# A change to a kernel

A Trainium2 kernel in Tile. Each change is traced through the code before it is run; then its result is given, and at the end why.

## The inputs

From the reference program:

~~~python
kernel_name = 'mk_prb_d2_jaxref_r8_9703f1'
~~~

The reference program's inputs, by name, type and shape:

~~~text
L0_attn_x: float32 [4, 256, 512]
L0_attn_Wq_d: float32 [512, 12]
L0_attn_bq_d: float32 [12]
L0_attn_W_qk: float32 [12, 128]
L0_attn_b_qk: float32 [128]
L0_attn_Wkv_d: float32 [512, 4]
L0_attn_bkv_d: float32 [4]
L0_attn_Wv_u: float32 [4, 512]
L0_attn_bv_u: float32 [512]
L0_attn_Wo: float32 [512, 512]
L0_attn_bo: float32 [512]
L0_ffn_W_gate: float16 [1792, 512]
L0_ffn_W_up: float16 [1792, 512]
L0_ffn_W_down: float16 [512, 1792]
L1_attn_in_proj_w: float32 [512, 2048]
L1_attn_conv_w: float32 [1024, 4]
L1_attn_conv_b: float32 [1024]
L1_attn_x_proj_w: float32 [64, 1024]
L1_attn_dt_proj_w: float32 [1024, 32]
L1_attn_dt_bias: float32 [1024]
L1_attn_A_log: float32 [1024, 16]
L1_attn_D_param: float32 [1024]
L1_attn_out_proj_w: float32 [512, 1024]
L1_attn_dt_ln_w: float32 [32]
L1_attn_B_ln_w: float32 [16]
L1_attn_C_ln_w: float32 [16]
L1_ffn_base_W: float32 [512, 512]
L1_ffn_router_W: float32 [8, 512]
L1_ffn_lora_A: float32 [8, 512, 16]
L1_ffn_lora_B: float32 [8, 16, 512]
~~~

## The kernel

This version passes the check below.

~~~python
from contextlib import ExitStack
import concourse.bass as bass
import concourse.tile as tile
from concourse import mybir
from concourse._compat import with_exitstack
F16 = mybir.dt.float16
F32 = mybir.dt.float32
F32R = mybir.dt.float32r
AF = mybir.ActivationFunctionType
ALU = mybir.AluOpType
AX = mybir.AxisListType
PSUM = bass.MemoryType.PSUM
DRAM = bass.MemoryType.DRAM
P = 128
B, S, D = 4, 256, 512
T = B * S
NTB = T // P
HC = D // P
NH, KVL, QL = 32, 4, 12
M = 1792
MC = M // P
DIN, NST, KC, RK = 1024, 16, 4, 32
DC = DIN // P
NE, LR = 8, 16
NG = 4
LN_EPS = 1e-5
RMS_EPS = 1e-6
C_ID, C_REP, C_MK, C_MQ, C_REV, C_BLK, C_END = 0, 128, 256, 260, 264, 280, 344
V_CW, V_CB, V_DB, V_AL, V_D, V_END = 0, 4, 5, 6, 22, 23
@with_exitstack
def block_kernel(
    ctx: ExitStack,
    tc: tile.TileContext,
    x_d: bass.AP,
    cst_d: bass.AP,
    wlat_d: bass.AP,
    wqk_d: bass.AP,
    blat_d: bass.AP,
    wvt_d: bass.AP,
    wo_d: bass.AP,
    bo_d: bass.AP,
    wgu_d: bass.AP,
    wd_d: bass.AP,
    inx_d: bass.AP,
    inz_d: bass.AP,
    vec_d: bass.AP,
    xp_d: bass.AP,
    dtw_d: bass.AP,
    lnw_d: bass.AP,
    ow_d: bass.AP,
    base_d: bass.AP,
    rl_d: bass.AP,
    lb_d: bass.AP,
    out_d: bass.AP,
):
    nc = tc.nc
    mm = nc.tensor.matmul
    ctx.enter_context(tc.manual_schedule())
    keep = ctx.enter_context(tc.tile_pool(name="keep", bufs=1))
    x = keep.tile([P, NTB, D], F32, name="x")
    cst = keep.tile([P, C_END], F32, name="cst")
    def load_block(tb, eng):
        eng.dma_start(x[:, tb, :], x_d[tb * P : (tb + 1) * P, :])
    load_block(0, nc.scalar)
    nc.sync.dma_start(cst, cst_d)
    load_block(1, nc.sync)
    load_block(2, nc.scalar)
    load_block(3, nc.sync)
    ident = cst[:, C_ID : C_ID + P]
    rep = cst[:, C_REP : C_REP + P]
    eps = keep.tile([P, 2], F32, name="eps")
    nc.vector.memset(eps[:, 0:1], LN_EPS)
    nc.vector.memset(eps[:, 1:2], RMS_EPS)
    l0 = ctx.enter_context(ExitStack())
    psmm = ctx.enter_context(tc.tile_pool(name="psmm", bufs=3, space=PSUM))
    ps0 = ExitStack()
    pssc = ps0.enter_context(tc.tile_pool(name="pssc", bufs=2, space=PSUM))
    psav = ps0.enter_context(tc.tile_pool(name="psav", bufs=1, space=PSUM))
    att = ExitStack()
    ap1 = att.enter_context(tc.tile_pool(name="att", bufs=1, side="right"))
    wlat = ap1.tile([P, HC, QL + P], F32, name="wlat")
    nc.sync.dma_start(wlat, wlat_d)
    wqk = ap1.tile([QL, 1 + 2 * P], F32, name="wqk")
    nc.sync.dma_start(wqk, wqk_d)
    blat = ap1.tile([P, 3], F32, name="blat")
    nc.sync.dma_start(blat, blat_d)
    mat = l0.enter_context(tc.tile_pool(name="mat", bufs=1))
    m_att = mat.tile([P, 2, D], F32, name="m_att")
    fold = ExitStack()
    make = fold.enter_context(tc.tile_pool(name="fold", bufs=1))
    wvt = make.tile([P, 4, P], F32, name="wvt")
    nc.scalar.dma_start(wvt, wvt_d)
    wo = make.tile([P, 4, D], F32, name="wo")
    nc.scalar.dma_start(wo, wo_d)
    bo = make.tile([1, D + P], F32, name="bo")
    nc.sync.dma_start(bo, bo_d)
    for tb in range(4, NTB):
        load_block(tb, nc.scalar if tb % 2 == 0 else nc.sync)
    idh = ident.rearrange("p (g h r) -> p g h r", g=4, h=4)
    zq = make.tile([P, 4, 4 + P], F32, name="zq")
    nc.gpsimd.memset(zq, 0.0)
    zs = make.tile([40, 4, P], F32, name="zs")
    nc.gpsimd.memset(zs, 0.0)
    zz = make.tile([40, S], F32, name="zz")
    nc.gpsimd.memset(zz, 0.0)
    selq = ap1.tile([P, 4, 4 + P], F32R, name="selq")
    selk = ap1.tile([40, 4, P], F32R, name="selk")
    ks = ap1.tile([40, S], F32R, name="ks")
    mask = ap1.tile([P, 8], F32, name="mask")
    zk = ap1.tile([P, NTB, 56], F32, name="zk")
    nc.gpsimd.memset(zk, 0.0)
    mpl2 = []
    for i in range(2):
        t = ap1.tile([P, 2, 4, 32], F32, name=f"mpl{i}")
        nc.gpsimd.memset(t, 0.0)
        mpl2.append(t)
    def selections():
        zh = zq[:, :, 4:].rearrange("p g (h r) -> p g h r", h=4)
        for r in (0, 8):
            nc.gpsimd.tensor_copy(zh[:, :, :, r : r + 4], idh[:, :, :, 0:4])
        nc.gpsimd.tensor_copy(selq, zq)
        for h4 in range(4):
            for k in range(2):
                nc.gpsimd.tensor_copy(
                    zs[32 * k : 32 * k + 8, h4, 32 * h4 + 8 * k : 32 * h4 + 8 * k + 8].rearrange(
                        "p (a r) -> p a r", a=2
                    ),
                    ident[32 * k : 32 * k + 8, 32 * k : 32 * k + 4].unsqueeze(1)
                    .to_broadcast([8, 2, 4]),
                )
            nc.gpsimd.tensor_copy(
                zs[0:8, h4, 32 * h4 + 16 : 32 * h4 + 24], ident[0:8, 4:5].to_broadcast([8, 8])
            )
        nc.gpsimd.tensor_copy(selk, zs)
        nc.gpsimd.tensor_copy(ks, zz)
    def masks():
        nc.vector.tensor_reduce(
            mask, ident.rearrange("p (h r) -> p r h", h=4)[:, 16:24, :], AX.X, ALU.add
        )
        nc.vector.tensor_scalar_mul(mask, mask, -1.0)
    def fold_att():
        for hf in range(2):
            pm = psmm.tile([P, D], F32, tag="mm", name="pm")
            for c in range(2):
                mm(pm, lhsT=wvt[:, 2 * hf + c, :], rhs=wo[:, 2 * hf + c, :],
                   start=(c == 0), stop=(c == 1 and hf == 1))
            if hf == 0:
                mm(pm, lhsT=bo[:, D : D + P], rhs=bo[:, 0:D], start=False, stop=True)
            nc.vector.tensor_copy(m_att[:, hf, :], pm)
    tok = {}
    def ln_begin(th):
        tok[th] = (
            ap1.tile([P, HC, 512], F32, tag="pe", name="xnT", bufs=2),
            tuple(ffn.tile([P, HC, 512], F32R, tag=f"x{n}", name=f"x{n}") for n in ("hi", "lo")),
            ap1.tile([P, 4, 2], F32, tag="ln_mv", name="mv"),
            ap1.tile([P, 4], F32, tag="ln_rs", name="rs"),
        )
    def ln_stats(th, i):
        mv = tok[th][2]
        st = ap1.tile([P, 6], F32, tag="ln_st", name="st", bufs=2)
        nc.vector.bn_stats(st, x[:, 4 * th + i, :])
        nc.vector.bn_aggr(mv[:, i, :], st)
    def ln_root(th, i, n):
        mv, rs = tok[th][2:]
        nc.scalar.activation(rs[:, i : i + n], mv[:, i : i + n, 1], AF.Sqrt, bias=eps[:, 0:1])
    def ln_scale(th, i, n):
        mv, rs = tok[th][2:]
        nc.vector.reciprocal(rs[:, i : i + n], rs[:, i : i + n])
        for k in range(i, i + n):
            xn = ap1.tile([P, D], F32, tag="ln_xn", name="xn", bufs=2)
            nc.vector.tensor_scalar(
                xn, x[:, 4 * th + k, :], mv[:, k, 0:1], rs[:, k : k + 1], ALU.subtract, ALU.mult
            )
            tok[th, k] = xn
    def ln_turn(th, i):
        xnT, (hi, lo) = tok[th][:2]
        pt = psmm.tile([P, HC, P], F32, tag="mm", name="pt")
        for hc in range(HC):
            nc.tensor.transpose(pt[:, hc, :], tok[th, i][:, hc * P : (hc + 1) * P], ident)
        w = slice(i * P, (i + 1) * P)
        nc.scalar.copy(hi[:, :, w], pt)
        nc.vector.tensor_tensor(lo[:, :, w], pt, hi[:, :, w].bitcast(F32), ALU.subtract)
        nc.scalar.copy(xnT[:, :, w], pt)
    qs, kms = {}, {}
    def latents(b):
        xnT = tok[b // 2][0][:, :, b % 2 * S : (b % 2 + 1) * S]
        pl = psmm.tile([P, 2, S], F32, tag="mm", name="pl")
        for hc in range(HC):
            mm(pl[:8, 0, :], lhsT=wlat[:, hc, QL : QL + 8], rhs=xnT[:, hc, :],
               start=(hc == 0), stop=(hc == HC - 1))
        kT = ap1.tile([8, S], F32, tag="kT", name="kT")
        nc.scalar.activation(kT, pl[:8, 0, :], AF.Identity, bias=blat[0:8, 2:3])
        nc.scalar.copy(ks[0:8, :], kT)
        nc.vector.tensor_tensor(ks[32:40, :], kT, ks[0:8, :].bitcast(F32), ALU.subtract)
        yield
        pc = psmm.tile([P, 2, S], F32, tag="mm", name="pc")
        for hc in range(HC):
            mm(pc[:QL, 0, :], lhsT=wlat[:, hc, 0:QL], rhs=xnT[:, hc, :],
               start=(hc == 0), stop=(hc == HC - 1))
        cq = ap1.tile([P, 512], F32, tag="rd", name="cq")[:QL, 0:S]
        nc.scalar.activation(cq, pc[:QL, 0, :], AF.Identity, bias=wqk[:, 0:1])
        yield
        km = ap1.tile([P, 4, S], F32R, tag="km", name="km", bufs=2)
        for h in range(2):
            p = psmm.tile([P, 2, S], F32, tag="mm", name="pkm")
            for i in range(2):
                mm(p[:, i, :], lhsT=selk[:, 2 * h + i, :], rhs=ks, start=True, stop=True)
            (nc.scalar.copy if h else nc.vector.tensor_copy)(km[:, 2 * h : 2 * h + 2, :], p)
        kms[b] = km
        yield
        pq = psmm.tile([P, 2, S], F32, tag="mm", name="pq")
        q8 = ap1.tile([P, 2, S], F32, tag="q8", name="q8")
        for hf in range(2):
            mm(pq[:, hf, :], lhsT=wqk[:, 1 + hf * P : 1 + (hf + 1) * P], rhs=cq,
               start=True, stop=True)
        for hf in range(2):
            nc.vector.tensor_scalar(
                q8[:, hf, :], pq[:, hf, :], blat[:, hf : hf + 1], 1.0 / KVL**0.5,
                ALU.add, ALU.mult,
            )
        part = [ap1.tile([P, 2, S], F32R, tag=f"q{n}", name=f"q{n}") for n in ("hi", "lo")]
        nc.scalar.copy(part[0], q8)
        nc.vector.tensor_tensor(part[1], q8, part[0].bitcast(F32), ALU.subtract)
        yield
        pz = psmm.tile([P, 2, 8], F32, tag="mm", name="pz")
        for i in range(2):
            nc.tensor.transpose(pz[:, i, :], kT[:, i * P : (i + 1) * P], ident[0:8, 0:8])
        nc.vector.tensor_copy(zk[:, 2 * b : 2 * b + 2, 24:32], pz)
        yield
        qg = ap1.tile([P, 4, 2, S], F32R, tag="qg", name="qg", bufs=2)
        qs[b] = qg
        for gq in range(4):
            p = psmm.tile([P, 2, S], F32, tag="mm", name="pqg")
            for hf in range(2):
                for k in range(2):
                    mm(p[:, hf, :], lhsT=selq[:, gq, 4 - 4 * k : 4 - 4 * k + P],
                       rhs=part[k][:, hf, :], start=(k == 0), stop=(k == 1))
            (nc.scalar.copy if gq % 2 else nc.vector.tensor_copy)(qg[:, gq], p)
            yield
    def scores_max(b, j):
        gq, hf, qb = j // 4, j // 2 % 2, j % 2
        sc = pssc.tile([P, 2, 512], F32, tag="sc", name="sc")
        for hp in range(2):
            mm(sc[:, hp, :], lhsT=qs[b][:, gq, hf, qb * P : (qb + 1) * P],
               rhs=kms[b][:, 2 * hp : 2 * hp + 2, :], start=True, stop=True)
        nc.vector.tensor_reduce(
            mpl2[b % 2][:, qb, :, 16 + 2 * gq + hf].rearrange("p (a i) -> p a i", a=2),
            sc.rearrange("p a (i k) -> p a i k", i=2), AX.X, ALU.max,
        )
    def put_max(b):
        pm = psmm.tile([P, S], F32, tag="mm", name="pmT")
        for qb in range(2):
            nc.tensor.transpose(
                pm[:, qb * P : (qb + 1) * P], mpl2[b % 2][:, qb].rearrange("p h r -> p (h r)"),
                ident,
            )
        for gq in range(4):
            for hf in range(2):
                g = 2 * gq + hf
                q = qs[b][:, gq, hf, :]
                nc.vector.scalar_tensor_tensor(
                    q, pm, mask[:, g : g + 1], q.bitcast(F32), ALU.mult, ALU.add
                )
    avs, pes = {}, {}
    def attend(b, k, t):
        c, h4 = k // 4, k % 4
        if t == 0:
            pes[b, k] = ap1.tile([P, 4, 512], F32, tag="pe", name="pe", bufs=2)
        sc = pssc.tile([P, 2, 512], F32, tag="sc", name="scT")
        for j in range(2):
            mm(sc[:, j, :], lhsT=kms[b][:, h4, c * P : (c + 1) * P], rhs=qs[b][:, 2 * t + j],
               start=True, stop=True)
        nc.scalar.activation(pes[b, k][:, 2 * t : 2 * t + 2, :], sc, AF.Exp)
    def weigh(b, k):
        c, h4 = k // 4, k % 4
        if k == 0:
            avs[b] = psav.tile([P, 2, S], F32, tag="av", name="av")
        for gq in range(4):
            mm(avs[b][32 * gq : 32 * gq + 32].rearrange("p a b -> p (a b)"),
               lhsT=zk[:, 2 * b + c, 24 - 8 * h4 : 56 - 8 * h4], rhs=pes[b, k][:, gq, :],
               start=(c == 0 and h4 == 0), stop=(c == 1 and h4 == 3))
    def normalize(b, ff):
        o8 = ap1.tile([P, 2, S], F32, tag="q8", name="o8")
        nc.scalar.copy(o8, avs[b])
        go(ff, 4)
        pd = psmm.tile([P, 2, S], F32, tag="mm", name="pden")
        mm(pd.rearrange("p a b -> p (a b)"), lhsT=rep, rhs=o8.rearrange("p a b -> p (a b)"),
           start=True, stop=True)
        rd = ap1.tile([P, 2, S], F32, tag="rd", name="rd")
        nc.vector.reciprocal(rd, pd)
        nc.vector.tensor_tensor(
            o8ns[b // 2][:, :, (b % 2) * S : (b % 2 + 1) * S], o8, rd, ALU.mult
        )
    o8ns, hids, wgus = {}, {}, {}
    NW = 2 * MC
    def load_w(i):
        if i < 2 * NW:
            t = ffn.tile([P, HC, P], F32R, tag="wgu", name="wgu", bufs=5)
            nc.gpsimd.dma_start(t, wgu_d[i % NW // 2, :, i % 2])
            wgus[i] = t
    def gate_up(th):
        hi, lo = hids[th]
        xs = tok[th][1]
        for m in range(MC):
            for k in range(2):
                i = th * NW + 2 * m + k
                load_w(i + 4)
                if th == 0 and k == 0 and m % 2 == 1:
                    nc.gpsimd.dma_start(wd[:, m - 1 : m + 1, :], wd_d[:, m - 1 : m + 1, :])
                ps = psmm.tile([P, 512], F32, tag="mm", name="pg" if k == 0 else "pu")
                for hc in range(HC):
                    for j in range(2):
                        mm(ps, lhsT=wgus[i][:, hc, :], rhs=xs[j][:, hc, :],
                           start=(hc == 0 and j == 0), stop=(hc == HC - 1 and j == 1))
                    if hc < HC - 1:
                        yield
                if k == 0:
                    g = ffn.tile([P, 512], F32, tag="g", name="g", bufs=2)
                    nc.scalar.activation(g, ps, AF.Silu)
                else:
                    nc.vector.tensor_tensor(g, g, ps, ALU.mult)
                    nc.gpsimd.tensor_copy(hi[:, m, :], g)
                    nc.vector.tensor_tensor(lo[:, m, :], g, hi[:, m, :].bitcast(F32), ALU.subtract)
                yield
    def down(th, i):
        tb = 4 * th + i
        po = psmm.tile([P, D], F32, tag="mm", name="po")
        for hf in range(2):
            mm(po, lhsT=o8ns[th][:, hf, i * P : (i + 1) * P], rhs=m_att[:, hf, :],
               start=(hf == 0), stop=False)
        yield
        for m in range(MC):
            for j in range(2):
                mm(po, lhsT=hids[th][j][:, m, i * P : (i + 1) * P], rhs=wd[:, m, :],
                   start=False, stop=(m == MC - 1 and j == 1))
            if m < MC - 1:
                yield
        nc.vector.tensor_tensor(x[:, tb, :], x[:, tb, :], po, ALU.add)
        yield
    def go(gen, n=1000):
        for _ in range(n):
            if next(gen, 1) == 1:
                break
    def hidden(th):
        o8ns[th] = hid.tile([P, 2, 512], F32, tag="o8n", name="o8n")
        hids[th] = tuple(
            hid.tile([P, MC, 512], F32R, tag=f"h{n}", name=f"h{n}") for n in ("hi", "lo")
        )
    def attention(b, ff, after):
        put_max(b)
        go(ff, 8)
        for k in range(8):
            attend(b, k, 0)
            go(ff, 1 if after else 2)
            attend(b, k, 1)
            go(ff, 1)
            if after:
                scores_max(b + 1, 2 * k)
            if k:
                weigh(b, k - 1)
            if after:
                scores_max(b + 1, 2 * k + 1)
            go(ff, 2)
        go(ff, 2)
        weigh(b, 7)
        go(ff, 1)
        normalize(b, ff)
    ffn = att.enter_context(tc.tile_pool(name="ffn", bufs=1, side="right"))
    for i in range(4):
        load_w(i)
    ln_begin(0)
    selections()
    for i in range(4):
        ln_stats(0, i)
        ln_root(0, i, 1)
        ln_scale(0, i, 1)
        ln_turn(0, i)
        if i == 1:
            first = latents(0)
            go(first, 2)
    masks()
    fold_att()
    fold.close()
    hid = l0.enter_context(tc.tile_pool(name="hid", bufs=1))
    wd = hid.tile([P, MC, D], F32R, name="wd")
    hidden(0)
    ff = gate_up(0)
    for _ in range(7):
        go(first, 1)
        go(ff, 1)
    second = latents(1)
    for j in range(16):
        scores_max(0, j)
        go(ff, 1)
        if j % 2 == 1:
            go(second, 1)
    go(second)
    attention(0, ff, True)
    attention(1, ff, False)
    go(ff)
    ff = (0 for i in range(4) for _ in down(0, i))
    ln_begin(1)
    for i in range(4):
        ln_stats(1, i)
    ln_root(1, 0, 4)
    go(ff, 6)
    for h in range(2):
        ln_scale(1, 2 * h, 2)
        go(ff, 2)
        for i in (2 * h, 2 * h + 1):
            ln_turn(1, i)
            go(ff, 2)
    first, second = latents(2), latents(3)
    for _ in range(9):
        go(first, 1)
        go(ff, 1)
    for j in range(16):
        scores_max(2, j)
        go(ff, 2)
        if j % 2 == 1:
            go(second, 1)
    go(second)
    go(ff)
    hidden(1)
    ff = gate_up(1)
    attention(2, ff, True)
    attention(3, ff, False)
    go(ff)
    att.close()
    ps0.close()
    w1 = ctx.enter_context(tc.tile_pool(name="w1", bufs=1, side="right"))
    psx = ctx.enter_context(tc.tile_pool(name="psx", bufs=1, space=PSUM))
    psy = ctx.enter_context(tc.tile_pool(name="psy", bufs=2, space=PSUM))
    scr = ctx.enter_context(tc.tile_pool(name="scr", bufs=2, space=DRAM))
    HALF = DC // 2
    NP = DC // 2
    NU = NST // NG
    PER = DC * NU
    xns, xcs, nrms, bcs, sts, dts, szs, rows = {}, {}, {}, {}, {}, {}, {}, {}
    live = {}
    def weights(d, c0):
        t = w1.tile([P, 2, HC, P], F32, tag="w_in", name="w_in", bufs=3)
        nc.sync.dma_start(t, d[:, c0 : c0 + 2])
        return t
    w_of = {}
    w_of["x", 0, 0] = weights(inx_d, 0)
    vec = w1.tile([P, DC, V_END], F32, name="vec")
    nc.sync.dma_start(vec, vec_d)
    w_of["x", 0, 1] = weights(inx_d, 2)
    xpw = w1.tile([P, DC, 64], F32, name="xpw")
    nc.sync.dma_start(xpw, xp_d)
    lnw = w1.tile([64, 1], F32, name="lnw")
    nc.sync.dma_start(lnw, lnw_d)
    dtw = w1.tile([RK, DIN], F32, name="dtw")
    nc.sync.dma_start(dtw, dtw_d)
    w_of["x", 0, 2] = weights(inx_d, 4)
    aneg = w1.tile([P, DC, NST], F32, name="aneg")
    dgs = w1.tile([P, DC, P], F32, name="dgs")
    pads = []
    for i in range(2):
        t = w1.tile([P, 2, KC - 1 + S], F32, name=f"pad{i}")
        nc.gpsimd.memset(t[:, :, 0 : KC - 1], 0.0)
        pads.append(t)
    def exp_set():
        nc.scalar.preload_act_table_set("natural_log_exp_and_others")
    def norm_stats(b):
        mv = w1.tile([P, 2, 2], F32, tag="mv1", name="mv1", bufs=2)
        for i in range(2):
            st = w1.tile([P, 6], F32, tag="st1", name="st1", bufs=2)
            nc.vector.bn_stats(st, x[:, 2 * b + i, :])
            nc.vector.bn_aggr(mv[:, i, :], st)
        rs = w1.tile([P, 2], F32, tag="rsn", name="rsn", bufs=2)
        nc.scalar.activation(rs, mv[:, :, 1], AF.Sqrt, bias=eps[:, 0:1])
        exp_set()
        live["ln", b] = mv, rs
    def norm_scale(b):
        mv, rs = live["ln", b]
        nc.vector.reciprocal(rs, rs)
        out = []
        for i in range(2):
            t = w1.tile([P, D], F32, tag="xnt", name="xnt", bufs=2)
            nc.vector.tensor_scalar(
                t, x[:, 2 * b + i, :], mv[:, i, 0:1], rs[:, i : i + 1], ALU.subtract, ALU.mult
            )
            out.append(t)
        live["xnt", b] = out
    def norm_turn(b, i):
        pt = psmm.tile([P, HC, P], F32, tag="mm", name="pt")
        for hc in range(HC):
            nc.tensor.transpose(pt[:, hc, :], live["xnt", b][i][:, hc * P : (hc + 1) * P], ident)
        live["pt", b, i] = pt
    def norm_copy(b, i):
        if i == 0:
            xns[b] = w1.tile([P, HC, S], F32, tag="xn1T", name="xn1T", bufs=2)
        nc.scalar.copy(xns[b][:, :, i * P : (i + 1) * P], live["pt", b, i])
    def px_mm(b, p, i):
        if i == 0:
            live["px", b, p] = psmm.tile([P, 2, S], F32, tag="mm", name="px")
        w, px = w_of["x", b, p], live["px", b, p]
        for hc in range(HC):
            mm(px[:, i, :], lhsT=w[:, i, hc, :], rhs=xns[b][:, hc, :],
               start=(hc == 0), stop=(hc == HC - 1))
    def conv_in(b, p):
        px = live["px", b, p]
        nc.scalar.copy(pads[p % 2][:, :, KC - 1 :], px)
        for i in range(2):
            v = vec[:, 2 * p + i, :]
            nc.scalar.activation(px[:, i, :], px[:, i, :], AF.Identity, bias=v[:, V_CB : V_CB + 1],
                                 scale=v[:, V_CW + KC - 1 : V_CW + KC])
    def conv_taps(b, p):
        if p == 0:
            xcs[b] = w1.tile([P, DC, S], F32, tag="xc", name="xc", bufs=2)
        px = live["px", b, p]
        for k in range(KC - 1):
            for i in range(2):
                nc.vector.scalar_tensor_tensor(
                    px[:, i, :] if k < KC - 2 else xcs[b][:, 2 * p + i, :],
                    pads[p % 2][:, i, k : k + S],
                    vec[:, 2 * p + i, V_CW + k : V_CW + k + 1],
                    px[:, i, :], ALU.mult, ALU.add,
                )
    def conv_silu(b, z=None):
        nc.scalar.activation(xcs[b], xcs[b], AF.Silu)
        if z is not None:
            gate_silu(*z)
        else:
            exp_set()
    def pp_mm(b, h):
        if h == 0:
            live["pp"] = psmm.tile([P, 2, S], F32, tag="mm", name="pp")
        for c in range(h * HALF, (h + 1) * HALF):
            mm(live["pp"][:64, 0, :], lhsT=xpw[:, c, :], rhs=xcs[b][:, c, :],
               start=(c == 0), stop=(c == DC - 1))
    def pp_square(b):
        pp = live["pp"]
        sq = w1.tile([64, S], F32, tag="sq", name="sq")
        nc.scalar.activation(sq, pp[:64, 0, :], AF.Square)
        mm(pp[:64, 1, :], lhsT=cst[:64, C_BLK : C_BLK + 64], rhs=sq, start=True, stop=True)
        live["rs"] = w1.tile([64, S], F32, tag="sq", name="rs1")
        nc.scalar.activation(live["rs"], pp[:64, 1, :], AF.Sqrt, bias=eps[:64, 1:2])
        exp_set()
    def pp_norm(b):
        rs = live["rs"]
        nc.vector.reciprocal(rs, rs)
        nrms[b] = w1.tile([64, S], F32, tag="nrm", name="nrm")
        nc.vector.scalar_tensor_tensor(
            nrms[b], live["pp"][:64, 0, :], lnw[:, 0:1], rs, ALU.mult, ALU.mult
        )
        bcs[b] = scr.tile([2 * NST, S], F32, tag="bc", name="bc")
        nc.sync.dma_start(bcs[b], nrms[b][RK:, :])
    def row(b, g, k, pool):
        t = pool.tile([P, NG, S], F32, tag=f"bc{g}{k}", name=f"bc{g}{k}")
        r0 = k * NST + g * NG
        nc.sync.dma_start(t, bcs[b][r0 : r0 + NG, :].partition_broadcast(P))
        rows[b, g, k] = t
    def step_in(b, h, q):
        if q == 0:
            dts[b, h] = w1.tile([P, HALF, S], F32, tag="dt", name="dt", bufs=2)
            live["u"] = w1.tile([P, HALF, S], F32, tag="u", name="u")
        pd = psmm.tile([P, 2, S], F32, tag="mm", name="pdt")
        for i in range(2):
            c = h * HALF + 2 * q + i
            mm(pd[:, i, :], lhsT=dtw[:, c * P : (c + 1) * P], rhs=nrms[b][0:RK, :],
               start=True, stop=True)
        for i in range(2):
            j = 2 * q + i
            db = vec[:, h * HALF + j, V_DB : V_DB + 1]
            nc.scalar.activation(live["u"][:, j, :], pd[:, i, :], AF.Abs, bias=db)
            nc.scalar.activation(dts[b, h][:, j, :], pd[:, i, :], AF.Relu, bias=db)
    def step_exp(b, h):
        u = live["u"]
        nc.scalar.activation(u, u, AF.Exp, scale=-1.0)
        live["lw"] = w1.tile([P, HALF, S], F32, tag="lw", name="lw")
        nc.scalar.activation(live["lw"], u, AF.Ln, bias=1.0)
    def step_one(b, h):
        live["e"] = w1.tile([P, HALF, S], F32, tag="e", name="e")
        nc.vector.tensor_scalar(live["e"], live["u"], 1.0, -1.0, ALU.add, ALU.add)
    def step_out(b, h, q, k):
        s = slice(2 * q, 2 * q + 2)
        e, dt = live["e"][:, s, :], dts[b, h][:, s, :]
        if k == 0:
            nc.gpsimd.tensor_tensor(e, live["u"][:, s, :], e, ALU.subtract)
        elif k == 1:
            nc.gpsimd.tensor_tensor(e, e, live["lw"][:, s, :], ALU.add)
        else:
            nc.gpsimd.tensor_tensor(dt, dt, e, ALU.add)
    def step_x(b, p):
        du = psx.tile([P, 2, S], F32, tag="du", name="du")
        q = 2 * (p % (NP // 2))
        nc.vector.tensor_tensor(
            du, dts[b, p // (NP // 2)][:, q : q + 2, :], xcs[b][:, 2 * p : 2 * p + 2, :], ALU.mult
        )
        live["du", b, p] = du
    def pz_mm(b, p, i):
        if i == 0:
            live["pz", b, p] = psmm.tile([P, 2, S], F32, tag="mm", name="pz1")
        w, pz = w_of["z", b, p], live["pz", b, p]
        for hc in range(HC):
            mm(pz[:, i, :], lhsT=w[:, i, hc, :], rhs=xns[b][:, hc, :],
               start=(hc == 0), stop=(hc == HC - 1))
    def gate_silu(b, h):
        for q in range(2):
            p = h * (NP // 2) + q
            szs[b, p] = act.tile([P, 2, S], F32, tag="sz", name="sz", bufs=4)
            nc.scalar.activation(szs[b, p], live["pz", b, p], AF.Silu)
        exp_set()
    def decays(u):
        b, c, g = u // PER, u % PER // NU, u % NU
        da = decay[u % len(decay)]
        for n in range(NG):
            k = g * NG + n
            nc.scalar.activation(da[:, n, 1:], dts[b, c // HALF][:, c % HALF, 1:], AF.Exp,
                                 scale=aneg[:, c, k : k + 1])
    def scan(u):
        b, c, g = u // PER, u % PER // NU, u % NU
        da = decay[u % len(decay)]
        du = live["du", b, c // 2][:, c % 2, :]
        bx = psx.tile([P, NG, S], F32, tag="bx", name="bx")
        nc.vector.tensor_tensor(
            bx, rows[b, g, 0], du.unsqueeze(1).to_broadcast([P, NG, S]), ALU.mult
        )
        h = act.tile([P, NG, S], F32, tag="h", name="h", bufs=2)
        nc.vector.tensor_tensor_scan(
            h.rearrange("p n t -> p (n t)"), da.rearrange("p n t -> p (n t)"),
            bx.rearrange("p n t -> p (n t)"), 0.0, ALU.mult, ALU.add,
        )
        hc = act.tile([P, NG, S], F32, tag="hc", name="hc", bufs=3)
        nc.gpsimd.tensor_tensor(hc, h, rows[b, g, 1], ALU.mult)
        live["hc", u] = hc
    def states_sum(u):
        b, c, g = u // PER, u % PER // NU, u % NU
        if g == 0:
            live["y", b, c] = psy.tile([P, 2, S], F32, tag="y", name="y")
        y, hc = live["y", b, c], live.pop(("hc", u))
        for j in range(2):
            mm(y, lhsT=ident, rhs=hc[:, 2 * j : 2 * j + 2, :],
               start=(g == 0 and j == 0), stop=(g == NU - 1 and j == 1))
        if g == 0:
            mm(y[:, 0, :], lhsT=dgs[:, c, :], rhs=xcs[b][:, c, :], start=False, stop=False)
    def fold_sum(b, c):
        ys = act.tile([P, S], F32, tag="ys", name="ys")
        nc.scalar.copy(ys, live["y", b, c][:, 1, :])
        live["ys", b, c] = ys
    def close_chunk(b, c):
        y = psx.tile([P, NG, S], F32, tag="bx", name="yw")[:, 0, :]
        nc.vector.tensor_tensor(y, live.pop(("y", b, c))[:, 0, :], live.pop(("ys", b, c)), ALU.add)
        nc.vector.tensor_tensor(xcs[b][:, c, :], y, szs[b, c // 2][:, c % 2, :], ALU.mult)
    def router(b, i):
        if i == 0:
            live["ml"] = act.tile([P, 2, NE + P], F32, tag="ml", name="ml")
        pr = psmm.tile([P, NE + P], F32, tag="mm", name="pr")
        for hc in range(HC):
            mm(pr, lhsT=xns[b][:, hc, i * P : (i + 1) * P], rhs=rl[:, hc, :],
               start=(hc == 0), stop=(hc == HC - 1))
        nc.scalar.copy(live["ml"][:, i, :], pr)
    m1 = w1.tile([P, 2], F32, name="m1")
    b2 = w1.tile([P, 2], F32, name="b2")
    ex = w1.tile([P, 2, NE], F32, name="ex")
    sel2 = w1.tile([P, 2, NE], F32, name="sel2")
    rev = cst[:, C_REV : C_REV + 2 * NE].rearrange("p (i e) -> p i e", e=NE)
    def over(v):
        return v.unsqueeze(2).to_broadcast([P, 2, NE])
    def first_of(out, tmp, val, top):
        nc.vector.tensor_reduce(top, val, AX.X, ALU.max)
        nc.vector.tensor_tensor(tmp, val, over(top), ALU.is_equal)
        nc.vector.tensor_tensor(tmp, tmp, rev, ALU.mult)
        nc.vector.tensor_reduce(m1, tmp, AX.X, ALU.max)
        nc.vector.tensor_tensor(out, tmp, over(m1), ALU.is_equal)
    def route_exp(b):
        lg = live["ml"][:, :, 0:NE]
        nc.vector.tensor_reduce(m1, lg, AX.X, ALU.max)
        nc.vector.tensor_tensor(ex, lg, over(m1), ALU.subtract)
        nc.scalar.activation(ex, ex, AF.Exp)
    def route(b):
        w = psx.tile([P, NG, S], F32, tag="bx", name="w")
        m2 = w[:, 0, 0:2]
        sel, best, tmp = (
            w[:, k, 0 : 2 * NE].rearrange("p (i e) -> p i e", e=NE) for k in (1, 2, 3)
        )
        first_of(sel, sel, ex, m2)
        nc.vector.scalar_tensor_tensor(best, sel, -4.0, ex, ALU.mult, ALU.add)
        first_of(sel2, tmp, best, b2)
        nc.vector.tensor_tensor(sel, sel, sel2, ALU.add)
        nc.vector.tensor_tensor(sel, sel, ex, ALU.mult)
        nc.vector.tensor_tensor(m2, m2, b2, ALU.add)
        nc.vector.reciprocal(b2, m2)
        nc.vector.scalar_tensor_tensor(sel, sel, 2.0, over(b2), ALU.mult, ALU.mult)
        mid = act.tile([P, 2, NE, LR], F32, tag="mid", name="mid")
        for i in range(2):
            nc.vector.tensor_tensor(
                mid[:, i], live["ml"][:, i, NE:].rearrange("p (e r) -> p e r", r=LR),
                sel[:, i, :].unsqueeze(2).to_broadcast([P, NE, LR]), ALU.mult,
            )
        live["mid"] = mid
    def expert_turn(b):
        pt = psmm.tile([P, S], F32, tag="mm", name="pt1")
        for i in range(2):
            nc.tensor.transpose(
                pt[:, i * P : (i + 1) * P], live["mid"][:, i].rearrange("p e r -> p (e r)"), ident
            )
        live["mt"] = act.tile([P, S], F32, tag="mt", name="mt")
        nc.scalar.copy(live["mt"], pt)
    def dense(b, i, k):
        if k == 0:
            live["po", i] = psmm.tile([P, D], F32, tag="mm", name="po1")
        po = live["po", i]
        for hc in (2 * k, 2 * k + 1):
            mm(po, lhsT=xns[b][:, hc, i * P : (i + 1) * P], rhs=bw[:, hc, :],
               start=(hc == 0), stop=False)
    def expert_out(b, i):
        mm(live["po", i], lhsT=live["mt"][:, i * P : (i + 1) * P], rhs=lb, start=False, stop=True)
    def add_x(b, i):
        tb = 2 * b + i
        nc.vector.tensor_tensor(x[:, tb, :], x[:, tb, :], live["po", i], ALU.add)
    def out_mm(b, i, c):
        if c == 0:
            live["yo", i] = psmm.tile([P, D], F32, tag="mm", name="po2")
        mm(live["yo", i], lhsT=xcs[b][:, c, i * P : (i + 1) * P], rhs=ow[:, c, :],
           start=(c == 0), stop=(c == DC - 1))
    def out_x(b, i):
        tb = 2 * b + i
        nc.vector.tensor_tensor(x[:, tb, :], x[:, tb, :], live["yo", i], ALU.add)
        nc.sync.dma_start(out_d[tb * P : (tb + 1) * P, :], x[:, tb, :])
    def load_x(b, p):
        w_of["x", b, p] = weights(inx_d, 2 * p)
    def load_z(b, p):
        w_of["z", b, p] = weights(inz_d, 2 * p)
    norm_stats(0)
    go(down(1, 0))
    norm_scale(0)
    nc.scalar.activation(aneg, vec[:, :, V_AL : V_AL + NST], AF.Exp)
    for i in range(2):
        norm_turn(0, i)
        norm_copy(0, i)
    nc.vector.tensor_scalar_mul(aneg, aneg, -1.0)
    for c in range(DC):
        nc.gpsimd.tensor_scalar(
            dgs[:, c, :], ident, vec[:, c, V_D : V_D + 1], 1.0, ALU.mult, ALU.mult
        )
    for p in range(NP):
        for i in range(2):
            px_mm(0, p, i)
        conv_in(0, p)
        conv_taps(0, p)
        if p == 0:
            load_x(0, 3)
        elif p < 3:
            load_z(0, p - 1)
    conv_silu(0)
    go(down(1, 1))
    pp_mm(0, 0)
    pp_mm(0, 1)
    pp_square(0)
    pp_norm(0)
    go(down(1, 2))
    for q in range(2):
        step_in(0, 0, q)
    step_exp(0, 0)
    step_one(0, 0)
    for q in range(2):
        for k in range(3):
            step_out(0, 0, q, k)
    row(0, 0, 0, w1)
    row(0, 0, 1, w1)
    go(down(1, 3))
    l0.close()
    act = ctx.enter_context(tc.tile_pool(name="act", bufs=1))
    decay = []
    for i in range(3):
        t = act.tile([P, NG, S], F32, name=f"decay{i}")
        nc.gpsimd.memset(t[:, :, 0:1], 0.0)
        decay.append(t)
    for g in range(1, NU):
        for k in range(2):
            row(0, g, k, act)
    bw = act.tile([P, HC, D], F32, name="bw")
    rl = act.tile([P, HC, NE + P], F32, name="rl")
    lb = act.tile([P, D], F32, name="lb")
    ow = act.tile([P, DC, D], F32, name="ow")
    for p in range(2):
        for i in range(2):
            pz_mm(0, p, i)
    nc.sync.dma_start(rl, rl_d)
    nc.sync.dma_start(bw, base_d)
    nc.sync.dma_start(lb, lb_d)
    nc.sync.dma_start(ow, ow_d)
    gate_silu(0, 0)
    step_x(0, 0)
    at = {}
    def put(b, s, f, *a):
        at.setdefault(b * PER + s, []).append((f, a))
    for b in range(B):
        nxt = b + 1
        if b:
            for i in range(2):
                for c in range(DC):
                    put(b, 4 * i + c // 2, out_mm, b - 1, i, c)
                put(b, 4 * i + 5, out_x, b - 1, i)
        put(b, 1, step_in, b, 1, 0)
        put(b, 2, step_in, b, 1, 1)
        put(b, 3, step_exp, b, 1)
        put(b, 4, step_one, b, 1)
        for q in range(2):
            for k in range(3):
                put(b, 5 + 3 * q + k, step_out, b, 1, q, k)
        put(b, 10, load_z, b, 2)
        put(b, 12, load_z, b, 3)
        for p in (2, 3):
            for i in range(2):
                put(b, 9 + 2 * p + i, pz_mm, b, p, i)
        if nxt == B:
            put(b, 17, gate_silu, b, 1)
        else:
            put(b, 1, norm_stats, nxt)
            put(b, 2, norm_scale, nxt)
            put(b, 3, norm_turn, nxt, 0)
            put(b, 4, norm_copy, nxt, 0)
            put(b, 4, norm_turn, nxt, 1)
            put(b, 5, norm_copy, nxt, 1)
            for p in range(NP):
                put(b, 2 + 2 * p, load_x, nxt, p)
                for i in range(2):
                    put(b, 6 + 2 * p + i, px_mm, nxt, p, i)
                put(b, 8 + 2 * p, conv_in, nxt, p)
                put(b, 9 + 2 * p, conv_taps, nxt, p)
            put(b, 17, conv_silu, nxt, (b, 1))
            put(b, 18, pp_mm, nxt, 0)
            put(b, 19, pp_mm, nxt, 1)
            put(b, 20, pp_square, nxt)
            put(b, 21, pp_norm, nxt)
            put(b, 22, step_in, nxt, 0, 0)
            put(b, 23, step_in, nxt, 0, 1)
            put(b, 23, step_exp, nxt, 0)
            put(b, 24, step_one, nxt, 0)
            for q in range(2):
                for k in range(3):
                    put(b, 24 + 3 * q + k, step_out, nxt, 0, q, k)
            put(b, 26, load_z, nxt, 0)
            put(b, 28, load_z, nxt, 1)
            for p in range(2):
                for i in range(2):
                    put(b, 28 + 2 * p + i, pz_mm, nxt, p, i)
            put(nxt, 0, gate_silu, nxt, 0)
            for g in range(NU):
                put(b, PER - NU + 1 + g, row, nxt, g, 0, w1 if g == 0 else act)
                put(b, PER - NU + 1 + g, row, nxt, g, 1, w1 if g == 0 else act)
        e = 0 if nxt < B else -14
        put(b, e + 19, router, b, 0)
        put(b, e + 20, router, b, 1)
        put(b, e + 21, route_exp, b)
        put(b, e + 22, route, b)
        put(b, e + 24, expert_turn, b)
        put(b, e + 24, dense, b, 0, 0)
        put(b, e + 25, dense, b, 0, 1)
        put(b, e + 26, dense, b, 1, 0)
        put(b, e + 27, dense, b, 1, 1)
        put(b, e + 27, expert_out, b, 0)
        put(b, e + 27, expert_out, b, 1)
        put(b, e + 28, add_x, b, 0)
        put(b, e + 28, add_x, b, 1)
    total = B * PER
    late = []
    decays(0)
    decays(1)
    for u in range(total + 3):
        if u + 2 < total:
            decays(u + 2)
        last = u - 2
        if last >= 0 and last % NU == NU - 1:
            fold_sum(last // PER, last % PER // NU)
        for f, a in at.get(u, ()):
            f(*a)
        if u < total:
            scan(u)
        if u % (2 * NU) == 2 * NU - 1 and u + 1 < total:
            step_x((u + 1) // PER, (u + 1) % PER // (2 * NU))
        last = u - 3
        if last >= 0 and last % NU == NU - 1:
            c = last % PER // NU
            close_chunk(last // PER, c)
            if last // PER == B - 1:
                late.append(c)
        if late and u >= total - PER + 18:
            c = late.pop(0)
            for i in range(2):
                out_mm(B - 1, i, c)
        if 1 <= u <= total:
            states_sum(u - 1)
    for i in range(2):
        for c in late:
            out_mm(B - 1, i, c)
        out_x(B - 1, i)
def _layout(i):
    import numpy as np
    def f32(shape):
        return np.zeros(shape, np.float32)
    def chunked(w, n=P):
        return w.reshape(-1, n, w.shape[1]).transpose(1, 0, 2)
    row = np.arange(P)
    hh, r, h4 = row // 8, row % 8, (row // 8) % 4
    cst = f32((P, C_END))
    cst[:, C_ID : C_ID + P] = np.eye(P)
    cst[:, C_REP : C_REP + P] = (r[:, None] == 4) & (hh[:, None] == hh[None, :])
    mask = h4[:, None] == np.arange(4)[None, :]
    cst[:, C_MK : C_MK + 4] = mask
    cst[:, C_MQ : C_MQ + 4] = np.where(r[:, None] == 4, -1.0, 1.0) * mask
    cst[:, C_REV : C_REV + 2 * NE] = np.tile(np.arange(NE, 0, -1), 2)[None, :]
    for a, z in ((0, RK), (RK, RK + NST), (RK + NST, RK + 2 * NST)):
        cst[a:z, C_BLK + a : C_BLK + z] = 1.0 / (z - a)
    wlat = f32((D, QL + P))
    wlat[:, :QL] = i["L0_attn_Wq_d"]
    wqk = f32((QL, 1 + 2 * P))
    wqk[:, 0] = i["L0_attn_bq_d"]
    blat = f32((P, 3))
    w4 = i["L0_attn_W_qk"].reshape(QL, 2, 16, KVL)
    b4 = i["L0_attn_b_qk"].reshape(2, 16, KVL)
    for k in range(KVL):
        wlat[:, QL + k :: 8] = i["L0_attn_Wkv_d"][:, k : k + 1]
        wqk[:, 1 + k :: 8] = w4[:, :, :, k].reshape(QL, 32)
        blat[k::8, 0:2] = b4[:, :, k].T
        blat[k::8, 2] = i["L0_attn_bkv_d"][k]
    blat[4::8, 2] = 1.0
    blat[5::8, 2] = 1.0
    wvt = f32((NH, 16, 16, 8))
    wv = i["L0_attn_Wv_u"].reshape(KVL, NH, 16)
    for h in range(NH):
        wvt[h, :, h % 16, :KVL] = wv[:, h, :].T
        wvt[h, :, h % 16, KVL] = i["L0_attn_bv_u"][h * 16 : (h + 1) * 16]
    bo = f32((1, D + P))
    bo[0, :D] = i["L0_attn_bo"]
    bo[0, D + 5] = 1.0
    wgu = np.stack([i["L0_ffn_W_gate"], i["L0_ffn_W_up"]])
    wgu = wgu.reshape(2, MC, P, HC, P).transpose(1, 4, 0, 3, 2)
    w_in = i["L1_attn_in_proj_w"].reshape(HC, P, 2, DC, P).transpose(2, 1, 3, 0, 4)
    vec = np.concatenate(
        [i["L1_attn_conv_w"], i["L1_attn_conv_b"][:, None], i["L1_attn_dt_bias"][:, None],
         i["L1_attn_A_log"], i["L1_attn_D_param"][:, None]], axis=1,
    )
    lora_a = i["L1_ffn_lora_A"].transpose(1, 0, 2).reshape(D, NE * LR)
    return {
        "x": i["L0_attn_x"].reshape(T, D),
        "cst": cst,
        "wlat": chunked(wlat),
        "wqk": wqk,
        "blat": blat,
        "wvt": wvt.reshape(4, P, P).transpose(1, 0, 2),
        "wo": chunked(i["L0_attn_Wo"]),
        "bo": bo,
        "wgu": wgu,
        "wd": chunked(i["L0_ffn_W_down"].T),
        "inx": w_in[0],
        "inz": w_in[1],
        "vec": chunked(vec),
        "xp": chunked(i["L1_attn_x_proj_w"].T),
        "dtw": i["L1_attn_dt_proj_w"].T,
        "lnw": np.concatenate(
            [i["L1_attn_dt_ln_w"], i["L1_attn_B_ln_w"], i["L1_attn_C_ln_w"]]
        )[:, None],
        "ow": chunked(i["L1_attn_out_proj_w"].T),
        "base": chunked(i["L1_ffn_base_W"].T),
        "rl": chunked(np.concatenate([i["L1_ffn_router_W"].T, lora_a], axis=1)),
        "lb": i["L1_ffn_lora_B"].reshape(NE * LR, D),
    }
def kernel(**inputs):
    import numpy as np
    import concourse.bacc as bacc
    from concourse.bass_utils import run_bass_kernel_spmd
    laid = _layout({k: np.asarray(v) for k, v in inputs.items()})
    nc = bacc.Bacc("TRN2", target_bir_lowering=False, num_devices=1)
    arrays, args = {}, []
    for name, a in laid.items():
        a = np.ascontiguousarray(a)
        arrays[f"in_{name}"] = a
        args.append(
            nc.dram_tensor(f"in_{name}", a.shape, mybir.dt.from_np(a.dtype), kind="ExternalInput").ap()
        )
    args.append(nc.dram_tensor("out_0", (T, D), F32, kind="ExternalOutput").ap())
    with tile.TileContext(nc) as tc:
        block_kernel(tc, *args)
    r = run_bass_kernel_spmd(nc, [arrays], core_ids=[0])
    return r.results[0]["out_0"].reshape(B, S, D)
~~~

## The check

Each version is built for the chip and then run in the instruction-level simulator with its race detector on. The run must end, and the outputs must be finite and agree with the reference within bounds. A version can fail by a data race, a semaphore race, a deadlock, NaN or inf, wrong values, a read of memory that it has not written, or a refusal by the build. The simulator fills memory that was never written with NaN and refuses most reads of bytes that still belong to an earlier tile. Tile gives a tile its slot at its first write; tiles of one tag take their slots in the order in which the code first writes them, while other ready work may be reordered; a deadlock over slots is found when the kernel is built.

## Change 1, to the kernel above

~~~diff
--- before.py
+++ after.py
@@ -63,8 +63,8 @@
         eng.dma_start(x[:, tb, :], x_d[tb * P : (tb + 1) * P, :])
     load_block(0, nc.scalar)
     nc.sync.dma_start(cst, cst_d)
-    load_block(1, nc.sync)
-    load_block(2, nc.scalar)
+    load_block(1, nc.scalar)
+    load_block(2, nc.sync)
     load_block(3, nc.sync)
     ident = cst[:, C_ID : C_ID + P]
     rep = cst[:, C_REP : C_REP + P]
@@ -86,16 +86,10 @@
     nc.sync.dma_start(blat, blat_d)
     mat = l0.enter_context(tc.tile_pool(name="mat", bufs=1))
     m_att = mat.tile([P, 2, D], F32, name="m_att")
+    live = {}
     fold = ExitStack()
     make = fold.enter_context(tc.tile_pool(name="fold", bufs=1))
-    wvt = make.tile([P, 4, P], F32, name="wvt")
-    nc.scalar.dma_start(wvt, wvt_d)
-    wo = make.tile([P, 4, D], F32, name="wo")
-    nc.scalar.dma_start(wo, wo_d)
-    bo = make.tile([1, D + P], F32, name="bo")
-    nc.sync.dma_start(bo, bo_d)
-    for tb in range(4, NTB):
-        load_block(tb, nc.scalar if tb % 2 == 0 else nc.sync)
+    bo = mat.tile([1, D + P], F32, name="bo")
     idh = ident.rearrange("p (g h r) -> p g h r", g=4, h=4)
     zq = make.tile([P, 4, 4 + P], F32, name="zq")
     nc.gpsimd.memset(zq, 0.0)
@@ -138,15 +132,21 @@
             mask, ident.rearrange("p (h r) -> p r h", h=4)[:, 16:24, :], AX.X, ALU.add
         )
         nc.vector.tensor_scalar_mul(mask, mask, -1.0)
-    def fold_att():
-        for hf in range(2):
-            pm = psmm.tile([P, D], F32, tag="mm", name="pm")
-            for c in range(2):
-                mm(pm, lhsT=wvt[:, 2 * hf + c, :], rhs=wo[:, 2 * hf + c, :],
-                   start=(c == 0), stop=(c == 1 and hf == 1))
-            if hf == 0:
-                mm(pm, lhsT=bo[:, D : D + P], rhs=bo[:, 0:D], start=False, stop=True)
-            nc.vector.tensor_copy(m_att[:, hf, :], pm)
+    def fold_load():
+        live["wvt"] = ap1.tile([P, 4, P], F32, tag="q8", name="wvt")
+        nc.sync.dma_start(live["wvt"], wvt_d)
+        live["wo"] = ap1.tile([P, 4, D], F32, tag="pe", name="wo", bufs=2)
+        nc.sync.dma_start(live["wo"], wo_d)
+        nc.sync.dma_start(bo, bo_d)
+    def fold_att(hf):
+        wvt, wo = live["wvt"], live["wo"]
+        pm = psmm.tile([P, D], F32, tag="mm", name="pm")
+        for c in range(2):
+            mm(pm, lhsT=wvt[:, 2 * hf + c, :], rhs=wo[:, 2 * hf + c, :],
+               start=(c == 0), stop=(c == 1 and hf == 1))
+        if hf == 0:
+            mm(pm, lhsT=bo[:, D : D + P], rhs=bo[:, 0:D], start=False, stop=True)
+        nc.scalar.copy(m_att[:, hf, :], pm)
     tok = {}
     def ln_begin(th):
         tok[th] = (
@@ -179,8 +179,12 @@
             nc.tensor.transpose(pt[:, hc, :], tok[th, i][:, hc * P : (hc + 1) * P], ident)
         w = slice(i * P, (i + 1) * P)
         nc.scalar.copy(hi[:, :, w], pt)
-        nc.vector.tensor_tensor(lo[:, :, w], pt, hi[:, :, w].bitcast(F32), ALU.subtract)
         nc.scalar.copy(xnT[:, :, w], pt)
+        tok[th, i] = pt
+    def ln_rest(th, i):
+        hi, lo = tok[th][1]
+        w = slice(i * P, (i + 1) * P)
+        nc.vector.tensor_tensor(lo[:, :, w], tok[th, i], hi[:, :, w].bitcast(F32), ALU.subtract)
     qs, kms = {}, {}
     def latents(b):
         xnT = tok[b // 2][0][:, :, b % 2 * S : (b % 2 + 1) * S]
@@ -282,15 +286,20 @@
     def normalize(b, ff):
         o8 = ap1.tile([P, 2, S], F32, tag="q8", name="o8")
         nc.scalar.copy(o8, avs[b])
-        go(ff, 4)
+        go(ff, 3)
         pd = psmm.tile([P, 2, S], F32, tag="mm", name="pden")
         mm(pd.rearrange("p a b -> p (a b)"), lhsT=rep, rhs=o8.rearrange("p a b -> p (a b)"),
            start=True, stop=True)
         rd = ap1.tile([P, 2, S], F32, tag="rd", name="rd")
-        nc.vector.reciprocal(rd, pd)
-        nc.vector.tensor_tensor(
-            o8ns[b // 2][:, :, (b % 2) * S : (b % 2 + 1) * S], o8, rd, ALU.mult
-        )
+        for i in range(2):
+            w = slice(i * P, (i + 1) * P)
+            nc.vector.reciprocal(rd[:, :, w], pd[:, :, w])
+            nc.vector.tensor_tensor(
+                o8ns[b // 2][:, :, b % 2 * S + i * P : b % 2 * S + (i + 1) * P],
+                o8[:, :, w], rd[:, :, w], ALU.mult,
+            )
+            if i == 0:
+                go(ff, 1)
     o8ns, hids, wgus = {}, {}, {}
     NW = 2 * MC
     def load_w(i):
@@ -346,12 +355,13 @@
         hids[th] = tuple(
             hid.tile([P, MC, 512], F32R, tag=f"h{n}", name=f"h{n}") for n in ("hi", "lo")
         )
-    def attention(b, ff, after):
+    def attention(b, ff, after, first, step, side=()):
         put_max(b)
-        go(ff, 8)
+        go(ff, first)
+        side = list(side)
         for k in range(8):
             attend(b, k, 0)
-            go(ff, 1 if after else 2)
+            go(ff, 1)
             attend(b, k, 1)
             go(ff, 1)
             if after:
@@ -360,56 +370,68 @@
                 weigh(b, k - 1)
             if after:
                 scores_max(b + 1, 2 * k + 1)
-            go(ff, 2)
-        go(ff, 2)
+            go(ff, step - 2)
+            if side:
+                f, *args = side.pop(0)
+                f(*args)
+        go(ff, 1)
         weigh(b, 7)
         go(ff, 1)
         normalize(b, ff)
     ffn = att.enter_context(tc.tile_pool(name="ffn", bufs=1, side="right"))
+    nc.scalar.preload_act_table_set("sqrt_and_others")
+    selections()
+    fold.close()
     for i in range(4):
         load_w(i)
     ln_begin(0)
-    selections()
-    for i in range(4):
+    for i in range(2):
         ln_stats(0, i)
         ln_root(0, i, 1)
+    for i in range(4):
         ln_scale(0, i, 1)
         ln_turn(0, i)
-        if i == 1:
-            first = latents(0)
-            go(first, 2)
-    masks()
-    fold_att()
-    fold.close()
+        if i < 2:
+            ln_stats(0, i + 2)
+            ln_root(0, i + 2, 1)
+        if i:
+            ln_rest(0, i - 1)
+    ln_rest(0, 3)
+    fold_load()
+    for tb in range(4, NTB):
+        load_block(tb, nc.sync)
     hid = l0.enter_context(tc.tile_pool(name="hid", bufs=1))
     wd = hid.tile([P, MC, D], F32R, name="wd")
     hidden(0)
     ff = gate_up(0)
-    for _ in range(7):
+    masks()
+    first, second = latents(0), latents(1)
+    for _ in range(9):
         go(first, 1)
         go(ff, 1)
-    second = latents(1)
     for j in range(16):
         scores_max(0, j)
-        go(ff, 1)
+        if j in (4, 8):
+            fold_att(j // 8)
+            go(ff, 1)
+        else:
+            go(ff, 2 if j % 3 else 1)
         if j % 2 == 1:
             go(second, 1)
     go(second)
-    attention(0, ff, True)
-    attention(1, ff, False)
+    attention(0, ff, True, 8, 4)
+    attention(1, ff, False, 8, 2, [(ln_begin, 1)] + [(ln_stats, 1, i) for i in range(4)]
+              + [(ln_root, 1, 0, 4), (ln_scale, 1, 0, 2)])
     go(ff)
     ff = (0 for i in range(4) for _ in down(0, i))
-    ln_begin(1)
+    go(ff, 4)
     for i in range(4):
-        ln_stats(1, i)
-    ln_root(1, 0, 4)
-    go(ff, 6)
-    for h in range(2):
-        ln_scale(1, 2 * h, 2)
+        ln_turn(1, i)
         go(ff, 2)
-        for i in (2 * h, 2 * h + 1):
-            ln_turn(1, i)
-            go(ff, 2)
+        if i == 1:
+            ln_scale(1, 2, 2)
+        ln_rest(1, i)
+        go(ff, 1)
     first, second = latents(2), latents(3)
     for _ in range(9):
         go(first, 1)
@@ -423,8 +445,8 @@
     go(ff)
     hidden(1)
     ff = gate_up(1)
-    attention(2, ff, True)
-    attention(3, ff, False)
+    attention(2, ff, True, 10, 4)
+    attention(3, ff, False, 10, 4)
     go(ff)
     att.close()
     ps0.close()
@@ -437,7 +459,6 @@
     NU = NST // NG
     PER = DC * NU
     xns, xcs, nrms, bcs, sts, dts, szs, rows = {}, {}, {}, {}, {}, {}, {}, {}
-    live = {}
     def weights(d, c0):
         t = w1.tile([P, 2, HC, P], F32, tag="w_in", name="w_in", bufs=3)
         nc.sync.dma_start(t, d[:, c0 : c0 + 2])
~~~

### Trace

**Step 1. The hunks in order.**
- Blocks 1 and 2 of `x` swap DMA queues.
- `live = {}` moves up. `wvt`/`wo` leave the `fold` pool, `bo` moves to `mat`, and the loads of blocks 4 to 7 leave this place.
- `fold_load` puts `wvt` under `ap1` tag "q8" and `wo` under tag "pe" (bufs=2). `fold_att(hf)` does one half and copies out on ScalarE.
- `ln_turn` keeps its PSUM tile in `tok[th, i]`; the new `ln_rest` writes `lo`.
- `normalize` works in two column halves.
- `attention` gains `first`, `step`, `side`.
- The driver is reordered: `selections()` and `fold.close()` early, `fold_load()` after the layer norm, `masks()` and all of `latents(0)` after it, `fold_att` inside the `scores_max` loop, and the layer norm of half 1 split between `side` and the loop over `down`.
- The step counts of `attention(2)` and `attention(3)` change, and the later `live = {}` goes.

**Step 2. The queue swap and the dictionary.** Each `x` block is still written once, before `ln_stats` reads it. `live` is made before `fold_load`, and its string keys "wvt" and "wo" meet no later reader. Nothing is lost here.

**Step 3. The fold pool.** What remains in it is `zq`, `zs`, `zz`. Their last readers are the copies into `selq`, `selk` and `ks` at the end of `selections()`, which now runs just before `fold.close()`. `bo` sits in `mat`, which closes with `l0`, after `fold_att`. Closed.

**Step 4. Tag "pe", two slots.** In order of first write: `xnT` (in `ln_turn(0, 0)`), `wo` (in `fold_load`), then `pes[0, 0]` (in `attend(0, 0, 0)`). The last reads of `xnT` come from `latents(1)`, drained by `go(second)` before `attention(0, ...)`. The last read of `wo` is in `fold_att(1)` at j = 8, also before it. Both slots come free before the third tile needs one. Size: [P,4,512] for each. Closed by the position of `attention(0, ff, True, 8, 4)`.

**Step 5. Tag "q8".** `ap1` is opened with `bufs=1`, and neither `live["wvt"] = ap1.tile([P, 4, P], F32, tag="q8", name="wvt")` nor `q8 = ap1.tile([P, 2, S], F32, tag="q8", name="q8")` gives a `bufs`. So there is one slot. Is `wvt` finished before the first `q8` is written?

First writes in code order: `wvt` by the DMA in `fold_load()`, then `q8` in `latents(0)`. The trips of `for _ in range(9): go(first, 1)` are:
- trip 1: `kT` and `ks`;
- trip 2: `cq`;
- trip 3: `km`;
- trip 4: `nc.vector.tensor_scalar(q8[:, hf, :], pq[:, hf, :], ...)`, the first write of `q8`;
- trip 5: `zk`;
- trips 6 to 9: the four `pqg` groups.

The readers of `wvt` are the matmuls of `fold_att(0)` and `fold_att(1)`. They are called by `if j in (4, 8): fold_att(j // 8)`, giving hf = 0 at j = 4 and hf = 1 at j = 8, in the loop that follows all nine trips. So `q8` of batch 0 needs the slot while both readers of `wvt` are still ahead in the code. `latents(1)` also reaches its `q8` at j = 7, before the second half.

**Step 6. Can the readers run early?** On TensorE, queue order places `fold_att(0)` behind `pqg` and behind `scores_max(0, 0..4)`. The `pqg` matmuls take `rhs=part[k][:, hf, :]`, and `part[0]` is copied from `q8`. The cycle is: `q8` write waits for `wvt`'s release; the release waits for the `fold_att` matmuls; those stand behind matmuls that need `q8`. The Trainium skill's TensorE page says MATMULs start and complete in program order and only LDWEIGHTS is pulled ahead, so the engine does not break the cycle.

If the scheduler could move ready work, would it help? `pm` is a tile of `psmm` tag "mm", and so are the `pqg` tiles ahead of it. First writes of one tag keep code order, so `pm` cannot be written before `pqg`, which needs `q8`. `manual_schedule()` points at code order in any case. The cycle stands either way.

**Step 7. The split layer norm.** In half 0 at most two `pt` tiles are live, since `ln_rest(0, i - 1)` follows `ln_turn(0, i)`; "mm" has three slots. `tok[th, i] = pt` replaces `xn` only after the transposes have read it. In half 1, `ln_scale(1, 2, 2)` comes after `ln_turn(1, 1)`, so the two "ln_xn" buffers are free. Between `ln_turn(1, i)` and `ln_rest(1, i)` the two steps of `down` can add at most an ending `po` and a new one: three tiles with `pt`. The list `side` holds seven entries for eight trips, and `ln_begin` comes first. Sound.

**Step 8. `normalize`, `fold_att`, step counts.** Both column halves cover 0 to 127 and 128 to 255 of each 256, on both `a` rows; `rd` and `o8ns` are written whole. `nc.scalar.copy(m_att[:, hf, :], pm)` reads PSUM and writes SBUF, as ScalarE may. `go(ff, step - 2)` with step 2 is an empty loop, and `go(ff)` drains the rest.

**Step 9. Weighing.** The only fault found is the one-slot "q8" tag, where `wvt` is held across `latents(0)`'s `q8`. It does not depend on timing: the dependency closes on itself in the first batch. Slots go out at build time, so the forecast is that the build reports a deadlock over the slot, before any value or race could be examined.

Verdict before the run: it deadlocks (chance of passing: 4 in 100).

### Result

The version deadlocked.

~~~text
DeadlockException: Deadlock detected!
Tile q8_260 (needed by I-263, InstTensorScalarPtr from kernel.py::221) is waiting for a slot of tag 'q8' (without tag= or offset=, a tile's tag is its name) of pool 'att' (bufs=1); all of that tag's slots are held by wvt_207.
Tile pu_279 (needed by I-280, InstMatmult from kernel.py::322) is waiting for a slot of tag 'mm' of pool 'psmm' (bufs=3); all of that tag's slots are held by pg_236, pq_259, pz_273.
If the tiles on a line above must be live at the same time, raise bufs= for their tag or give some of them another tag.
  line 999, in kernel: with tile.TileContext(nc) as tc:
~~~

## Trying a fix

Step 5 found it, and step 6 the cycle: q8_260 is batch 0's `q8` and wvt_207 holds the one slot. The "mm" line, pu_279 behind pq_259, follows. `wvt` needs 2048 bytes idle until `fold_att(1)`; the two-slot "ln_xn" tag has exactly that.

~~~diff
--- before.py
+++ after.py
@@ -134,5 +134,5 @@
         nc.vector.tensor_scalar_mul(mask, mask, -1.0)
     def fold_load():
-        live["wvt"] = ap1.tile([P, 4, P], F32, tag="q8", name="wvt")
+        live["wvt"] = ap1.tile([P, 4, P], F32, tag="ln_xn", name="wvt", bufs=2)
         nc.sync.dma_start(live["wvt"], wvt_d)
         live["wo"] = ap1.tile([P, 4, D], F32, tag="pe", name="wo", bufs=2)
~~~

All four `xn` of half 0 are read by their transposes before `fold_load()`, and the next `xn` comes in `attention(1)`, after `fold_att(1)`. So `wvt` blocks nobody, and `q8` is free. No space is added, which matters: the open pools, `bo` in `mat` included, sum to about 212,064 bytes of roughly 212,992. Remaining risk is that tight total, or a fault in the reordered layer norm that the deadlock hid. Chance of passing: 87 in 100.

The patched version passed the check.

The pass confirms that `q8` was the fault and that "ln_xn" has room for `wvt`; nothing was run on a chip. The patch cures the fault and keeps the change whole. The load of `wvt` now waits for a half-0 `xn` to be read. By the code's order, calling both halves of `fold_att` before trip 4 should also serve, at the cost of their place inside the `scores_max` loop; that was not run. No hunk was tested alone.

## Why change 1 failed

The deciding rule is Tile's: a tile needs a slot at its first write, and a held slot returns only after its tile's last reader. Where those readers stand behind work that needs the same slot, no order exists. Before the change, `wvt` lay in the `fold` pool with a place of its own, and its readers ran before that pool closed, so it never competed with `q8`.

On a chip. The build stops while the instructions are being ordered, so no program exists and nothing reaches a chip.

The trace in hindsight. Steps 5 and 6 decided the case, and both hold: the one slot, the trip that first writes `q8`, the later calls of `fold_att`, and the cycle on TensorE.

Step 3 places the copy into `selq` at the end of `selections()`, where it stands before the `h4` loop. It is still ahead of `fold.close()`, so nothing changes.

Step 6 followed the cycle through the `pqg` matmuls of trip 6. The message shows a block one trip earlier, at `pu_279` on trip 5, because the three `mm` slots were full; the trace did not count `mm` there. Its remark on `manual_schedule()` rested on builder behaviour that is not printed, but its verdict did not depend on that remark.

Half 1 of the layer norm, the split `normalize` and the step counts could not be judged from the failing build. The patched version keeps them and passed with them together.

To carry over. When a change lends a slot of a tag to a tile that is loaded early, count the tag's slots and list its first writes in code order, unrolling the generators. Check that no reader of the borrowed tile stands behind work that needs the slot it holds, be it by data, by an engine's queue or by the order of another tag. Placing every reader in the code before the first write that needs the slot is the simple way to be sure.
